# Order of the sync engine's input prefetch and denominator traffic in the first attention layer's pipeline step

A Trainium2 kernel in raw Bass, reviewed for correctness before it was run.

## The reference

~~~python
import numpy as np
import jax
import jax.numpy as jnp
def _softmax(x, axis=-1):
    return jax.nn.softmax(x, axis=axis)
def _gelu(x):
    return jax.nn.gelu(x, approximate=True)
def _silu(x):
    return jax.nn.silu(x)
def _sigmoid(x):
    return jax.nn.sigmoid(x)
def _layernorm(x, axis=-1, eps=1e-05):
    m = jnp.mean(x, axis=axis, keepdims=True)
    v = jnp.var(x, axis=axis, keepdims=True)
    return (x - m) / jnp.sqrt(v + eps)
def _scatter_add(tgt, idx, src, axis=0):
    return tgt.at[idx].add(src)
def _segment_sum(src, seg, n):
    return jax.ops.segment_sum(src, seg, n)
kernel_name = 'mk_cond_resid_d4_seqx_r4_d019be'
def setup_inputs(seed: int=0):
    np.random.seed(seed)
    _w = jnp.asarray
    def _rec_inputs():
        import jax
        import jax.numpy as jnp
        _rk = jax.random.key(seed)
        x = 7.22e-05 + 1 * jax.random.normal(jax.random.fold_in(_rk, 1), (16, 256, 512), jnp.float32)
        _lenS = 256 - jax.random.randint(jax.random.fold_in(_rk, 7), (16,), 0, max(1, 256 // 4) + 1, jnp.int32)
        _lenS2 = 256 - jax.random.randint(jax.random.fold_in(_rk, 8), (16,), 0, max(1, 256 // 4) + 1, jnp.int32)
        cond_2048 = jax.random.bernoulli(jax.random.fold_in(_rk, 11), 0.5063, (16, 512)).astype(jnp.float32)
        return (x, cond_2048)
    x, cond_2048 = _rec_inputs()
    def _L0_cond_setup():
        import jax, jax.numpy as jnp
        import numpy as np
        NH = 8
        NEG = -1e+30
        key = jax.random.key(seed)
        k1, k2, k3, k4 = jax.random.split(key, 4)
        B, D, T = (4, 256, 512)
        x = jax.random.normal(k1, (B, D, T), dtype=jnp.float32)
        mask = jax.random.randint(k2, (B, T), 0, 2).astype(jnp.float32)
        lim = float(np.sqrt(6.0 / (D + D)))
        Wq = jax.random.uniform(k3, (D, D), dtype=jnp.float32, minval=-lim, maxval=lim)
        Wo = jax.random.uniform(k4, (D, D), dtype=jnp.float32, minval=-lim, maxval=lim)
        return {'x': x, 'mask': mask, 'Wq': Wq, 'Wo': Wo}
    _L0_cond_all = _L0_cond_setup()
    _L0_cond_in = {k: v for k, v in _L0_cond_all.items() if k in ('Wq', 'Wo')}
    del _L0_cond_all
    def _L1_cond_setup():
        import jax, jax.numpy as jnp
        import numpy as np
        key = jax.random.key(seed)
        k1, k2 = jax.random.split(key)
        B, T, C, K = (4, 1024, 512, 4)
        x = jax.random.normal(k1, (B, T, C), dtype=jnp.float32)
        w = jax.random.normal(k2, (K, 1, C), dtype=jnp.float32) * 0.1
        return {'x': x, 'w': w}
    _L1_cond_all = _L1_cond_setup()
    _L1_cond_in = {k: v for k, v in _L1_cond_all.items() if k in ()}
    del _L1_cond_all
    def _L2_cond_setup():
        import jax, jax.numpy as jnp
        import numpy as np
        B, T, D = (16, 128, 512)
        key = jax.random.key(seed)
        k0, k1, k2, k3 = jax.random.split(key, 4)
        scale = 1.0 / np.sqrt(D)
        return {'initial_state': jax.random.normal(k0, (B, D), jnp.float32), 'inputs': jax.random.normal(k1, (B, T, D), jnp.float32), 'W_ih': jax.random.normal(k2, (D, 3 * D), jnp.float32) * scale, 'W_hh': jax.random.normal(k3, (D, 3 * D), jnp.float32) * scale, 'b_ih': jnp.zeros((3 * D,), jnp.float32), 'b_hh': jnp.zeros((3 * D,), jnp.float32)}
    _L2_cond_all = _L2_cond_setup()
    _L2_cond_in = {k: v for k, v in _L2_cond_all.items() if k in ('W_ih', 'W_hh', 'b_ih', 'b_hh')}
    del _L2_cond_all
    def _L3_cond_setup():
        import jax, jax.numpy as jnp
        import numpy as np
        import math
        D_MODEL = 256
        NUM_HEAD = 16
        NEG_INF = -1e+30
        key = jax.random.key(seed)
        k_x, k_m, k_q, k_k, k_v = jax.random.split(key, 5)
        B, C, T = (4, D_MODEL, 512)
        x = jax.random.normal(k_x, (B, C, T), dtype=jnp.float32)
        mask = (jax.random.uniform(k_m, (B, T)) < 0.9).astype(jnp.float32)
        limit = math.sqrt(6.0 / (C + C))
        Wq = jax.random.uniform(k_q, (C, C), minval=-limit, maxval=limit, dtype=jnp.float32)
        Wk = jax.random.uniform(k_k, (C, C), minval=-limit, maxval=limit, dtype=jnp.float32)
        Wv = jax.random.uniform(k_v, (C, C), minval=-limit, maxval=limit, dtype=jnp.float32)
        b = jnp.zeros((1,), dtype=jnp.float32)
        return {'x': x, 'mask': mask, 'Wq': Wq, 'Wk': Wk, 'Wv': Wv, 'b': b}
    _L3_cond_all = _L3_cond_setup()
    _L3_cond_in = {k: v for k, v in _L3_cond_all.items() if k in ('Wq', 'Wk', 'Wv', 'b')}
    del _L3_cond_all
    return {'x': x, 'cond_2048': cond_2048, 'L0_cond_Wq': _L0_cond_in['Wq'], 'L0_cond_Wo': _L0_cond_in['Wo'], 'L2_cond_W_ih': _L2_cond_in['W_ih'], 'L2_cond_W_hh': _L2_cond_in['W_hh'], 'L2_cond_b_ih': _L2_cond_in['b_ih'], 'L2_cond_b_hh': _L2_cond_in['b_hh'], 'L3_cond_Wq': _L3_cond_in['Wq'], 'L3_cond_Wk': _L3_cond_in['Wk'], 'L3_cond_Wv': _L3_cond_in['Wv'], 'L3_cond_b': _L3_cond_in['b']}
def reference(x, cond_2048, L0_cond_Wq, L0_cond_Wo, L2_cond_W_ih, L2_cond_W_hh, L2_cond_b_ih, L2_cond_b_hh, L3_cond_Wq, L3_cond_Wk, L3_cond_Wv, L3_cond_b):
    import jax
    import jax.numpy as jnp
    def _L0_cond_ref(x, mask, Wq, Wo):
        import jax, jax.numpy as jnp
        import numpy as np
        NH = 8
        NEG = -1e+30
        B, D, T = x.shape
        dk = D // NH
        scale = 1.0 / jnp.sqrt(jnp.asarray(dk, x.dtype))
        xt = jnp.transpose(x, (0, 2, 1))
        q = xt @ Wq.T
        qh = q.reshape(B, T, NH, dk).transpose(0, 2, 1, 3)
        scores = scale * jnp.einsum('bhqd,bhkd->bhqk', qh, qh)
        cmask = mask[:, None, None, :]
        rmask = mask[:, None, :, None]
        logits = (scores * cmask + (1.0 - cmask) * NEG) * rmask
        attn = jax.nn.softmax(logits, axis=-1)
        ctx = jnp.einsum('bhqk,bhkd->bhqd', attn, qh)
        ctx = ctx.transpose(0, 2, 1, 3).reshape(B, T, D)
        out = ctx @ Wo.T
        return jnp.transpose(out, (0, 2, 1))
    def _L1_cond_ref(x, w):
        import jax, jax.numpy as jnp
        import numpy as np
        K = w.shape[0]
        C = x.shape[-1]
        y = jax.lax.conv_general_dilated(x, w, window_strides=(1,), padding=[(K - 1, 0)], dimension_numbers=('NHC', 'HIO', 'NHC'), feature_group_count=C)
        return y
    def _L2_cond_ref(initial_state, inputs, W_ih, W_hh, b_ih, b_hh):
        import jax, jax.numpy as jnp
        import numpy as np
        B, T, D = (16, 128, 512)
        def cell(h, x):
            gi = x @ W_ih + b_ih
            gh = h @ W_hh + b_hh
            i_r, i_z, i_n = jnp.split(gi, 3, axis=-1)
            h_r, h_z, h_n = jnp.split(gh, 3, axis=-1)
            r = jax.nn.sigmoid(i_r + h_r)
            z = jax.nn.sigmoid(i_z + h_z)
            n = jnp.tanh(i_n + r * h_n)
            h_new = (1.0 - z) * n + z * h
            return (h_new, h_new)
        xs = jnp.swapaxes(inputs, 0, 1)
        _, hs = jax.lax.scan(cell, initial_state, xs)
        return jnp.swapaxes(hs, 0, 1)
    def _L3_cond_ref(x, mask, Wq, Wk, Wv, b):
        import jax, jax.numpy as jnp
        import numpy as np
        import math
        D_MODEL = 256
        NUM_HEAD = 16
        NEG_INF = -1e+30
        B, C, T = x.shape
        H = NUM_HEAD
        Dh = C // H
        def proj(W):
            y = jnp.einsum('oc,bct->bto', W, x)
            return y.reshape(B, T, H, Dh).transpose(0, 2, 1, 3)
        Q, K, V = (proj(Wq), proj(Wk), proj(Wv))
        att = jnp.einsum('bhqd,bhkd->bhqk', Q, K) * (1.0 / math.sqrt(Dh))
        att = att + b[0]
        m = mask[:, None, None, :]
        att = att * m + (1.0 - m) * NEG_INF
        att = jax.nn.softmax(att, axis=-1)
        y = jnp.einsum('bhqk,bhkd->bhqd', att, V)
        y = y.transpose(0, 2, 1, 3).reshape(B, T, C)
        return y.transpose(0, 2, 1)
    x = x + _L0_cond_ref(x, cond_2048, L0_cond_Wq, L0_cond_Wo)
    x = x + _L1_cond_ref(x, cond_2048[:, None, :])
    x = x + _L2_cond_ref(cond_2048, x, L2_cond_W_ih, L2_cond_W_hh, L2_cond_b_ih, L2_cond_b_hh)
    x = x + _L3_cond_ref(x, cond_2048, L3_cond_Wq, L3_cond_Wk, L3_cond_Wv, L3_cond_b)
    return x
_drawn_inputs = setup_inputs
def setup_inputs(seed=0):
    import zlib
    import numpy as np
    out = dict(_drawn_inputs(seed))
    spreads = {'L2_cond_b_ih': (0.0, 0.1), 'L2_cond_b_hh': (0.0, 0.289)}
    factors = {}
    for name, (base, spread) in spreads.items():
        noise = np.random.default_rng([zlib.crc32(name.encode()), seed]).standard_normal(out[name].shape)
        drawn = base * np.exp(spread * noise) if base else spread * noise
        out[name] = jnp.asarray(drawn.astype(out[name].dtype))
    for name, factor in factors.items():
        out[name] = (out[name] * factor).astype(out[name].dtype)
    return out
~~~

## The kernel before

This version passed the check below.

Parts that the change does not touch are left out, as marked.

~~~python
from contextlib import ExitStack
import math
import concourse.bass as bass
from concourse import mybir
F32 = mybir.dt.float32
BF16 = mybir.dt.bfloat16
F16 = mybir.dt.float16
ACT = mybir.ActivationFunctionType
ALU = mybir.AluOpType
AX_X = mybir.AxisListType.X
P = 128
B, C, T = 16, 256, 512
CC, TC = C // P, T // P
TAPS = 16
PAD = TAPS - 1
GATES = 3
NEG = -1e20
H0, D0 = 8, 32
H3, D3 = 16, 16
QW = 32
GH = 4
LAST = B - 1
REGION = 2 * 4 * H0 * T
CW = 32
CHUNKS = C // CW
UNIT = 2.0 ** 11
def wait(eng, sem, value):
    if not (isinstance(value, int) and value <= 0):
        eng.wait_ge(sem, value)
def keep_busy(pe, g, out, n):
    for _ in range(n):
        pe.matmul(out[:, 0:P], g.ident[:, :], g.ident[:, :], start=True, stop=True)
class Counts:
    def __init__(self, eng, s, pairs):
        self.s, self.made = s, None
        if not isinstance(s, int):
            self.made = {p: eng.snap(eng.to_reg(p[0] * s + p[1])) for p in pairs}
    def __call__(self, k, c):
        return k * self.s + c if self.made is None else self.made[k, c]
def active(s, off):
    return not isinstance(s, int) or 0 <= s + off <= LAST
def pipeline(eng, step, last):
    for s in range(-2, last + 1):
        step(s, s % 2)
class Ring:
# ... lines 46 to 54 left out
    def free(self, eng, s, n):
        m = n
        while True:
            m -= 1
            if m < 0:
                m, s = len(self.tasks) - 1, s - 1
            if isinstance(s, int) and s < -2:
                return
            _, kind, idx, off, per = self.tasks[m]
# ... lines 64 to 87 left out
def setup_part(nc, g):
    with ExitStack() as ctx:
        sb = lambda name, shape, dt: ctx.enter_context(nc.sbuf_tensor(name, shape, dt))
        sem = lambda name: ctx.enter_context(nc.semaphore(name))
# ... lines 92 to 116 left out
            for slot, (rows, gate) in enumerate(((bias_sum, 0), (bias_f[0], 2), (bias_f[1], 2), (bias_sum, 1))):
                sp.dma_start(g.bias_dram[slot:slot + 1, :], rows[gate:gate + 1, :]).then_inc(bias_stored, 16)
            sp.wait_ge(unit_set, 1)
            sp.dma_start(g.unit, unit_sb[:, :]).then_inc(unit_stored, 16)
            sp.wait_ge(rows_stored, 16)
            sp.wait_ge(bias_stored, 64)
            sp.wait_ge(unit_stored, 16)
        @block.gpsimd
        def _(pool):
            pool.memset(g.ident[:, :], 0.0).then_inc(zeroed, 1)
            pool.wait_ge(zeroed, 1)
            pool.affine_select(out=g.ident[:, :], in_=g.ident[:, :], compare_op=ALU.not_equal, fill=1.0,
                               base=0, pattern=[[-1, P]], channel_multiplier=1).then_inc(ident_ready, 1)
            pool.wait_ge(ident_ready, 1)
            pool.memset(unit_sb[:, :], UNIT).then_inc(unit_set, 1)
        @block.tensor
        def _(pe):
            pe.wait_ge(ident_ready, 1)
            pe.wait_ge(loaded, 16)
            for k in range(TC):
                last = pe.transpose(g.bank[0][:, k * TAPS:(k + 1) * TAPS], cond_sb[:, k * P:(k + 1) * P],
                                    g.ident[0:B, 0:B])
            last.then_inc(condT_ready, 1)
        @block.vector
        def _(dve):
            dve.wait_ge(loaded, 16)
            count = [0]
            def link(ins):
                count[0] += 1
                ins.then_inc(chain, 1)
                dve.wait_ge(chain, count[0])
            link(dve.tensor_scalar(inv_sb[:, :], cond_sb[:, :], -1.0, 1.0, ALU.mult, ALU.add))
            link(dve.tensor_scalar(rows_sb[:, :], inv_sb[:, :], NEG * math.sqrt(D0), None, ALU.mult))
            dve.wait_ge(condT_ready, 1)
            dve.tensor_copy(g.condT[:, :, :].rearrange("p k b -> p (k b)"), g.bank[0][:, 0:TC * TAPS])\
               .then_inc(rows_ready, 1)
            dve.wait_ge(bias_loaded, 32)
            dve.tensor_tensor(bias_sum[:, :], bias_f[0][:, :], bias_f[1][:, :], ALU.add).then_inc(bias_ready, 1)
def l0_part(nc, g):
    scale = 1.0 / math.sqrt(D0)
    SLOTS = 16
    AT = {"mtb": 1, "q1": 3, "v1": 5, "mta": 10, "q0": 11, "v0": 13, "out": 15, "reciprocal": 7, "sums": 10}
    SCALE = (11, 13)
    SEGS = 8
    NPART = 4
    with ExitStack() as ctx:
        sb = lambda name, shape, dt: ctx.enter_context(nc.sbuf_tensor(name, shape, dt))
        sem = lambda name: ctx.enter_context(nc.semaphore("l0_" + name))
        probs = sb("l0_probs", [P, 8, 2, T], F32)
        spare = Arena(g.region[:, 4 * TC * TC * GATES * P:])
        xin = spare.take([P, CC, T], F32)
        xres = sb("l0_xres", [P, CC, T], F32)
        mask_bc = Arena(g.region[:, REGION - 2 * T:]).take([P, T], F32)
        qu = spare.take([P, T], F32)
        kq = sb("l0_kq", [P, 2, CC, T], F32)
        v_sb = sb("l0_v", [P, 2, TC, C], F32)
        wq = sb("l0_wq", [P, CC, C], F32)
        wo = sb("l0_wo", [P, CC, C], F32)
        maxes = sb("l0_maxes", [P, 2, TC, GH], F32)
        rest = sb("l0_max_rest", [P, TC, GH], F32)
        spread = sb("l0_max_spread", [P, 2, TC, GH, QW], BF16)
        max_rows = sb("l0_max_rows", [P, 2, T], BF16)
        key_rows = sb("l0_key_rows", [P, 2, T], BF16)
        ctx_sb = sb("l0_ctx", [P, 2, CC, T], F32)
        den_sb = sb("l0_den", [P, T], F32)
        den_c = sb("l0_den_c", [P, H0 * T // P], F32)
        rden_bc = sb("l0_rden", [P, T], F32)
        ones = sb("l0_ones", [P, QW], F32)
        ident_b = sb("l0_ident", [P, P], BF16)
        tiny = sb("l0_tiny", [P, 1], F32)
        w_raw = xres
        pairs, o_ps, d_ps = g.exp_ps + [g.bank45], g.bank[6], g.bank[7]
        w_loaded, w_turned, w_taken = sem("w_loaded"), sem("w_turned"), sem("w_taken")
        rows_set, ones_ready, spread_set, ident_set = sem("rows_set"), sem("ones_ready"), sem("spread_set"), sem("ident_set")
        pad_set = sem("pad_set")
        x_loaded, xres_loaded, mask_loaded, keys_loaded = (
            sem("x_loaded"), sem("xres_loaded"), sem("mask_loaded"), sem("keys_loaded"))
        den_stored, den_read, rden_stored, rden_loaded = (
            sem("den_stored"), sem("den_read"), sem("rden_stored"), sem("rden_loaded"))
        kinds = ("st", "max", "q0", "q1", "v0", "v1", "mta", "mtb", "out")
        ready = {k: sem(k + "_ready") for k in kinds}
        taken = {k: sem(k + "_taken") for k in kinds}
        kq_done = [sem("kq0_done"), sem("kq1_done")]
        o_done, d_done, added = sem("o_done"), sem("d_done"), sem("added")
        split_chain, split_done, masks_set = sem("split_chain"), sem("split_done"), [sem("masks_lo_set"), sem("masks_hi_set")]
        o_taken, d_taken = sem("o_taken"), sem("d_taken")
        recip_done, ctx_ready = sem("recip_done"), sem("ctx_ready")
        conv_done = sem("conv_done")
        order = []
        for slot in range(SLOTS):
            order += [(slot, "st", slot, 0, 16), (slot, "max", slot, 1, 16)]
            for kind, off in (("mtb", 0), ("q1", 1), ("v1", 1), ("mta", 1), ("q0", 2), ("v0", 2), ("out", -1)):
                if AT[kind] == slot:
                    order.append((slot, kind, 0, off, 1))
        assert len(order) % len(pairs) == 0
        tasks = Ring(order, taken, pairs)
        block = ctx.enter_context(nc.Block())
        def max_tile(slot):
            return slot // 8, slot % 8 // 2, 1 - slot % 2
        @block.sync
        def _(sp):
            def load_x(b):
                sp.dma_start(xin[:, :, :], g.x[bass.ds(b, 1)].rearrange("o (c p) t -> p (o c) t", c=CC)).then_inc(x_loaded, 16)
            def load_mask(b):
                sp.dma_start(mask_bc[:, :], g.cond[bass.ds(b, 1), :].broadcast_to([P, T])).then_inc(mask_loaded, 16)
            def load_keys(b, par):
                sp.dma_start(key_rows[3:P:QW, par, :], g.rows[0, bass.ds(b, 1), :].broadcast_to([GH, T])).then_inc(keys_loaded, 16)
            def store_den(grp, count):
                wait(sp, d_taken, count)
                sp.dma_start(g.den_dram[GH * grp:GH * grp + GH, :], den_sb[0:P:QW, :]).then_inc(den_stored, 16)
            def load_rden(grp, count):
                wait(sp, ctx_ready, count)
                for j in range(GH):
                    sp.dma_start(rden_bc[QW * j:QW * j + QW, :],
                                 g.rden_dram[GH * grp + j:GH * grp + j + 1, :].broadcast_to([QW, T]))\
                      .then_inc(rden_loaded, 16)
            load_x(0)
            for n, w in enumerate((g.l0_wq, g.l0_wo)):
                sp.dma_start(w_raw[:, n, :].rearrange("p (m c) -> p m c", m=CC),
                             w.rearrange("(m p) c -> p m c", m=CC)).then_inc(w_loaded, 16)
            load_mask(0)
            sp.wait_ge(rows_set, 1)
            load_keys(0, 0)
            PAIRS = [(1, -1), (1, 0), (1, 1), (1, 2), (2, -2), (2, -1), (2, 0), (2, 1), (16, 0), (32, 0), (128, -128)]
            def step(s, par):
                if isinstance(s, int) and s > LAST:
                    wait(sp, ready["out"], s - 1)
                    sp.dma_start(xres[:, :, :], g.x[s - 1:s].rearrange("o (c p) t -> p (o c) t", c=CC)).then_inc(xres_loaded, 16)
                    return
                n = Counts(sp, s, PAIRS)
                if active(s, -1):
                    store_den(1, n(2, 0))
                    wait(sp, den_stored, n(32, 0))
                    sp.dma_start(den_c[:, :], g.den_dram[0:H0, :].rearrange("h (a n) -> (h a) n", n=H0 * T // P))\
                      .then_inc(den_read, 16)
                    wait(sp, recip_done, n(1, 0))
                    wait(sp, rden_loaded, n(128, -128))
                    sp.dma_start(g.rden_dram[0:H0, :].rearrange("h (a n) -> (h a) n", n=H0 * T // P), den_c[:, :])\
                      .then_inc(rden_stored, 16)
                    wait(sp, rden_stored, n(16, 0))
                    load_rden(0, n(2, -2))
                    wait(sp, ready["out"], n(1, -1))
                    if isinstance(s, int) and s == 1:
                        sp.wait_ge(w_turned, 2)
                    sp.dma_start(xres[:, :, :], g.x[bass.ds(s - 1, 1)].rearrange("o (c p) t -> p (o c) t", c=CC))\
                      .then_inc(xres_loaded, 16)
                if active(s, 1):
                    wait(sp, ready["st"], n(16, 0))
                if active(s, 2) and not (isinstance(s, int) and s == -2):
                    wait(sp, ready["q1"], n(1, 2))
                    load_x(s + 2)
                    wait(sp, kq_done[1], n(1, 2))
                    load_mask(s + 2)
                if active(s, 1) and not (isinstance(s, int) and s == -1):
                    load_keys(s + 1, 1 - par)
                if active(s, -1):
                    load_rden(1, n(2, -1))
                if active(s, 0) and not (isinstance(s, int) and s == LAST):
                    store_den(0, n(2, 1))
            pipeline(sp, step, LAST + 1)
        def sums_made(s, seg, hp):
            return 12 * s + 6 * (seg // 4) + 2 * (seg % 4 - 1) + hp + 1
        @block.gpsimd
        def _(pool):
            pool.memset(g.x1[:, :, :, 0:PAD], 0.0).then_inc(pad_set, 1)
            def set_masks(half, kind, b):
                count = b
                if not isinstance(b, int):
                    count = pool.snap(pool.to_reg(b))
                wait(pool, ready[kind], count)
                if not isinstance(b, int):
                    b = pool.snap(pool.to_reg(count + 0))
                pool.tensor_copy(spread[:, half, :, :, 3:4],
                                 g.condT[:, :, bass.ds(b, 1)].rearrange("p k (o u) -> p k o u", u=1).broadcast_to([P, TC, GH, 1]))\
                    .then_inc(masks_set[half], 1)
            def add_tiles(s, seg, hp):
                own, before = 2 * (seg % 4) + hp, 2 * (seg % 4 - 1) + hp
                wait(pool, o_done, SEGS * s + seg + 1)
                if seg % 4 > 1:
                    wait(pool, added, sums_made(s, seg - 1, hp))
                pool.tensor_tensor(probs[:, own, :, :], probs[:, own, :, :], probs[:, before, :, :], ALU.add).then_inc(added, 1)
            def step(s, par):
                if active(s, 1):
                    set_masks(0, "mta", s + 1)
                    set_masks(1, "mtb", s + 1)
                if active(s, 0) and s != LAST:
                    for seg in range(SEGS):
                        for hp in range(2 if seg % 4 else 0):
                            add_tiles(s, seg, hp)
            pool.wait_ge(spread_set, 1)
            pipeline(pool, step, LAST + 1)
        @block.scalar
        def _(act):
            def evac_max(half, kind, b):
                wait(act, ready[kind], b + 1)
                wait(act, ready["st"], 16 * b - 8 * (1 - half))
                act.activation(max_rows[:, half, :], tasks.bank_of(kind)[:, 0, :].bitcast(BF16)[:, 0:T], ACT.Copy)\
                   .then_inc(taken[kind], 1)
            def evac_q(idx, kind, b):
                wait(act, ready[kind], b + 1)
                wait(act, kq_done[1 - idx], b + idx)
                wait(act, ready["v1" if idx == 0 else "v0"], b + idx)
                act.activation(qu[:, :], tasks.bank_of(kind)[:, 0, :], ACT.Copy).then_inc(taken[kind], 1)
            def evac_v(idx, kind, b, par):
                wait(act, ready[kind], b + 1)
                wait(act, o_done, SEGS * (b - 2) + 4 * (idx + 1))
                act.activation(v_sb[:, par, :, idx * P:idx * P + P],
                               tasks.bank_of(kind)[:, 0, :].rearrange("p (k o) -> p k o", k=TC), ACT.Copy)\
                   .then_inc(taken[kind], 1)
            def load_gru_weights(n):
                if n < 2 * TC * GATES:
                    which, k, slot = n // (TC * GATES), n // GATES % TC, n % GATES
                    w, dram, gate = gru_weights(g)[which], (g.l2_wi, g.l2_wh)[which], (0, 2, 1)[slot]
                    act.dma_start(w[:, k, slot, :], dram[k * P:k * P + P, gate * T:gate * T + T]).then_inc(g.gru_w_loaded, 16)
            def load_gru_biases(j):
                act.wait_ge(kq_done[1], B)
                for slot in range(4):
                    rows = bass.AP(tensor=g.bias_dram.tensor, offset=g.bias_dram.offset + slot * T + j * QW,
                                   ap=[[0, QW], [P, TC], [1, QW]])
                    act.dma_start(g.gru_bias[QW * j:QW * j + QW, slot, :].rearrange("p (c f) -> p c f", c=TC), rows)\
                       .then_inc(g.gru_bias_loaded, 16)
            def evac_sums(s, par, grp):
                wait(act, o_done, SEGS * s + 4 * (grp + 1))
                wait(act, ready["out"], s - 1)
                act.activation(ctx_sb[:, par, grp, :], o_ps[:, :], ACT.Copy).then_inc(o_taken, 1)
            def evac_den(s, grp):
                wait(act, d_done, 2 * s + grp + 1)
                wait(act, den_stored, 16 * (2 * s + grp))
                act.activation(den_sb[:, :], d_ps[:, :], ACT.Copy).then_inc(d_taken, 1)
            def step(s, par):
                for slot in range(SLOTS):
                    seg, hp = slot // 2, slot % 2
                    if active(s, 0):
                        if s == LAST and seg >= 4:
                            wait(act, d_done, 2 * s + seg // 2 - 1)
                        elif seg % 4 == 3:
                            wait(act, d_done, 2 * s + seg // 4)
                        else:
                            wait(act, added, sums_made(s if seg >= 4 else s - 1, (seg + 4) % 8 + 1, hp))
                        wait(act, ready["st"], 16 * s + slot + 1)
                        act.activation(probs[:, 2 * (seg % 4) + hp, :, :], tasks.bank_of("st", slot)[:, :, :], ACT.Exp, scale=scale)\
                           .then_inc(taken["st"], 1)
                    if isinstance(s, int) and s in (0, 1):
                        load_gru_weights(SLOTS * s + slot)
                    if isinstance(s, int) and s == LAST and slot in (3, 5, 7, 11):
                        load_gru_biases((3, 5, 7, 11).index(slot))
                    if slot == 1 and active(s, -1):
                        evac_sums(s - 1, 1 - par, 1)
                    if slot == 4 and active(s, -1) and s <= LAST:
                        evac_den(s - 1, 1)
                    if slot == AT["mtb"] and active(s, 0):
                        evac_max(1, "mtb", s)
                    if slot == AT["q1"] and active(s, 1):
                        evac_q(1, "q1", s + 1)
                    if slot == AT["v1"] and active(s, 1):
                        evac_v(1, "v1", s + 1, 1 - par)
                    if slot == AT["mta"] and active(s, 1):
                        evac_max(0, "mta", s + 1)
                    if slot == AT["sums"] - 1 and active(s, 0):
                        evac_sums(s, par, 0)
                    if slot == 12 and active(s, 0) and s != LAST:
                        evac_den(s, 0)
                    if slot == AT["q0"] and active(s, 2):
                        evac_q(0, "q0", s + 2)
                    if slot == AT["v0"] and active(s, 2):
                        evac_v(0, "v0", s + 2, par)
                    if slot == AT["out"] and active(s, -1):
                        wait(act, ready["out"], s)
                        act.activation(g.x1[:, :, bass.ds(s - 1, 1), PAD:],
                                       tasks.bank_of("out")[:, :, :].rearrange("p i (k o c) -> p (i k) o c", k=2, o=1), ACT.Copy)\
                           .then_inc(taken["out"], 1)
            pipeline(act, step, LAST + 1)
            act.wait_ge(ones_ready, 1)
            act.activation(tiny[:, :], ones[:, 0:1], ACT.Sigmoid)
        @block.vector
        def _(dve):
            dve.memset(key_rows[:, :, :], -1.0).then_inc(rows_set, 1)
            dve.memset(spread[:, :, :, :, :], 0.0).then_inc(spread_set, 1)
            dve.memset(ones[:, :], 1.0).then_inc(ones_ready, 1)
            dve.tensor_copy(ident_b[:, :], g.ident[:, :]).then_inc(ident_set, 1)
            dve.wait_ge(w_turned, 1)
            dve.tensor_copy(wq[:, :, :].rearrange("p c o -> p (c o)"), g.bank[0][:, :]).then_inc(w_taken, 1)
            dve.wait_ge(w_turned, 2)
            dve.tensor_copy(wo[:, :, :].rearrange("p c o -> p (c o)"), g.bank[1][:, :]).then_inc(w_taken, 1)
            def split(half, kind, b):
# ... lines 402 to 416 left out
            CONV = TAPS * TC
# ... lines 418 to 442 left out
            def step(s, par):
                for slot in range(SLOTS):
                    if active(s, 1):
# ... lines 446 to 451 left out
                        if slot % 8 == 7:
                            split(half, "mtb" if half else "mta", s + 1)
                    for kind, idx, off in (("q1", 1, 1), ("q0", 0, 2)):
                        if slot == AT[kind] and active(s, off):
                            b = s + off
                            wait(dve, taken[kind], b + 1)
                            wait(dve, mask_loaded, 16 * (b + 1))
                            wait(dve, ready["st"], 16 * (b - 2) + 8 * (idx + 1))
                            dve.tensor_tensor(kq[:, par if idx == 0 else 1 - par, idx, :], qu[:, :], mask_bc[:, :], ALU.mult)\
                               .then_inc(kq_done[idx], 1)
                    if isinstance(s, int) and (s, slot) in ((LAST, 10), (LAST + 1, 2)):
                        invert_last(s - LAST)
                    if isinstance(s, int) and (s, slot) in ((LAST, 14), (LAST + 1, 2)):
                        scale_last(s - LAST)
                    if isinstance(s, int) and s > LAST:
                        conv_early(SLOTS * (s - LAST) + slot)
                        continue
# ... lines 469 to 471 left out
                    if slot in SCALE and active(s, -1):
# ... lines 473 to 475 left out
                        dve.tensor_tensor(ctx_sb[:, 1 - par, grp, :], ctx_sb[:, 1 - par, grp, :], rden_bc[:, :], ALU.mult)\
                           .then_inc(ctx_ready, 1)
                    if isinstance(s, int) and s >= LAST:
                        conv_early(SLOTS * (s - LAST) + slot)
            pipeline(dve, step, LAST + 1)
# ... lines 481 to 484 left out
        def _(pe):
# ... lines 486 to 497 left out
            def products(s, par, slot):
                seg, hp = slot // 2, slot % 2
                grp, kt = seg // 4, seg % 4
                half, qt, mp = max_tile(slot)
                at = {kind: next(n for n, t in enumerate(tasks.tasks) if t[1] == kind and t[2] == slot) for kind in ("st", "max")}
                if active(s, 0):
                    if slot % 8 == 0:
                        wait(pe, taken["mtb" if grp else "mta"], s + 1)
                        wait(pe, keys_loaded, 16 * (s + 1))
                    tasks.free(pe, s, at["st"])
                    for i in range(2):
                        row = QW * (2 * hp + i)
                        pe.matmul(tasks.bank(at["st"])[:, i, :], key_rows[row:row + NPART, par, kt * P:kt * P + P],
                                  max_rows[row:row + NPART, grp, :], start=True, stop=False)
                if active(s, 1):
                    if slot % 8 == 0:
                        wait(pe, kq_done[half], s + 2)
                    tasks.free(pe, s, at["max"])
                    for i in range(2):
# ... lines 517 to 520 left out
                if active(s, 0):
                    for i in range(2):
                        rows = slice(QW * (2 * hp + i), QW * (2 * hp + i) + QW)
                        last = pe.matmul(tasks.bank(at["st"])[:, i, :], kq[rows, par, grp, kt * P:kt * P + P], kq[rows, par, grp, :],
                                         start=False, stop=True)
                    last.then_inc(ready["st"], 1)
            def weighted_sums(s, par, seg):
                grp, kt = seg // 4, seg % 4
                wait(pe, taken["st"], 16 * s + 2 * seg + 2)
                if kt == 0:
                    wait(pe, taken["v1" if grp else "v0"], s + 1)
# ... lines 532 to 543 left out
            def denominators_last(n):
                grp = n // 2
                if n % 2 == 0:
                    pe.wait_ge(d_taken, 2 * LAST + grp)
                pe.wait_ge(taken["st"], 16 * LAST + 4 * n + 4)
                for seg in (2 * n, 2 * n + 1):
                    for j in range(GH):
# ... lines 551 to 553 left out
            def task(s, par, n, kind):
                out = tasks.bank(n)
                if kind in ("q0", "q1"):
                    idx, b = (0, s + 2) if kind == "q0" else (1, s + 1)
                    wait(pe, x_loaded, 16 * (b + 1))
# ... lines 559 to 561 left out
                if kind in ("v0", "v1"):
                    q, b = ("q0", s + 2) if kind == "v0" else ("q1", s + 1)
                    wait(pe, taken[q], b + 1)
                    for kt in range(TC):
# ... lines 566 to 586 left out
            def step(s, par):
                for slot in range(SLOTS):
                    products(s, par, slot)
                    if isinstance(s, int) and s == -1:
                        keep_busy(pe, g, o_ps, 2)
                    if isinstance(s, int) and s > LAST and slot == AT["out"]:
                        pe.wait_ge(o_taken, 2 * B)
                        keep_busy(pe, g, o_ps, 20)
                    for n, (_, kind, idx, off, per) in tasks.at(slot):
                        if kind not in ("st", "max") and active(s, off):
                            tasks.free(pe, s, n)
                            task(s, par, n, kind)
# ... lines 599 to 618 left out
def gru_part(nc, g):
    G2 = 2 * P
    HALF = B
    SWAP = [(i + HALF) % QW for i in range(QW)]
    with ExitStack() as ctx:
        sb = lambda name, shape, dt: ctx.enter_context(nc.sbuf_tensor(name, shape, dt))
        sem = lambda name: ctx.enter_context(nc.semaphore("gru_" + name))
# ... lines 626 to 643 left out
        N = C
        PAIRS = CW // 2
        CONV = (TAPS - 1) * TC
# ... lines 647 to 655 left out
        def _(pool):
# ... lines 657 to 660 left out
            def add(t, p):
                q = 1 - p
                if isinstance(t, int):
                    wait(pool, hT_ready, 2 * t + 2)
                else:
# ... lines 666 to 676 left out
            def chunk(n, last=False):
                for q in range(PAIRS):
                    if q == PAIRS - 1 and not last:
                        pool.wait_ge(conv_done, CONV * (n + 1))
                    pair_steps(PAIRS * n + q, q % 2, not (last and q == PAIRS - 1), last and q == 0)
            pool.tensor_copy(x_st[:, 0, :, :, :], first_chunk(g)[:, :, :, 0:2].rearrange("p k b t -> p k t b")).then_inc(x_ready, 1)
            pool.memset(hT[:, :, :, :], 0.0).then_inc(hT0_ready, 1)
# ... lines 684 to 698 left out
        def _(pe):
            pe.wait_ge(g.gru_w_loaded, 16 * 2 * TC * GATES)
            def feed(pair, par, gate, ks):
                out = (r_ps[par], n_ps[par], z_ps[par])[gate]
                if 0 in ks:
                    if gate == 0:
                        wait(pe, x_ready, pair + 1)
                    if not (isinstance(pair, int) and pair < 2):
                        wait(pe, biased, GATES * (pair - 2) + gate + 1)
                for k in ks:
# ... lines 709 to 742 left out
        def _(act):
# ... lines 744 to 752 left out
            def step(pair, par, more=None):
                for p in range(2):
# ... lines 755 to 763 left out
                    act.activation(z_sb[:, :], z_ps[par][:, 0:P], ACT.Sigmoid).then_inc(z_done, 1)
                    if p == 0 and more is not None:
                        begin(*more)
                if not (isinstance(pair, int) and pair + 2 >= N // 2):
                    prefill(par, 2 * pair + 2)
            def chunk(n, last=False):
                for q in range(PAIRS):
                    step(PAIRS * n + q, q % 2, (n + 2, q // 2) if q % 2 and q < 2 * TC and not last else None)
            act.wait_ge(copied, 2)
            for tt in range(TC):
# ... lines 774 to 779 left out
        def _(dve):
# ... lines 781 to 799 left out
            def step(pair, par, taps, after=()):
                gates = n_ps[par]
                for p in range(2):
# ... lines 803 to 808 left out
                    dve.tensor_tensor(a_ps[:, 0:P], gates[:, 0:P], m_sb[:, :], ALU.add).then_inc(a_done, 1)
                    if not (isinstance(t, int) and t == 0):
                        dve.stream_shuffle(h_swap[:, :], h_sb[:, :], SWAP).then_inc(swap_done, 1)
                    wait(dve, n_done, t + 1)
# ... lines 813 to 845 left out
def l3_part(nc, g):
    AUG = 3 * D3
    KMAX, KALL = AUG + 4, AUG + 7
    HALF = P // 2
    TOP, LOW = 2.0 ** 9, 65504.0
    SLOTS = 32
    SEGS = 16
    GROUPS, HH = H3 // GH, H3 // 2
    LOADS = 6
    AT = {("xn", 0): ((2, 2),), ("mtb", 0): ((4, 0),), ("xn", 1): ((6, 2),), ("q", 0): ((8, 2), (10, 2)), ("q", 1): ((12, 2), (14, 2)),
# ... lines 856 to 858 left out
    LAST_OUT = [(LAST, 11), (LAST, 19), (LAST, 27), (LAST + 1, 1)]
    FIRST = 4
    VW = D3 + 1
    DEN = H3 * T // P
    PLACES = (((0, 2), (1,)), ((0, 1), (2,)))
    STORES = 3
    with ExitStack() as ctx:
        sb = lambda name, shape, dt: ctx.enter_context(nc.sbuf_tensor(name, shape, dt))
        sem = lambda name: ctx.enter_context(nc.semaphore("l3_" + name))
# ... lines 868 to 924 left out
        PER = {"xn": 2, "q": 2, "k": 2, "v": 2, "mta": 1, "mtb": 1}
        def tile_at(slot):
            return (slot - FIRST) % SLOTS, 0 if slot < FIRST else 1
        def parts_at(slot):
            return [(kind, idx, part, part == len(AT[kind, idx]) - 1, off) for kind, idx in AT
                    for part, (at, off) in enumerate(AT[kind, idx]) if at == slot]
        order = [entry for slot in range(SLOTS) for entry in ((slot, "st", slot, 0, SLOTS), (slot, "max", *tile_at(slot), SLOTS))]
        taken["st"] = exp_done
        ring = Ring(order, taken, pairs, [n % 3 for n in range(2 * SLOTS - 1)] + [1])
        first_parts = sorted((AT[kind, idx][0], kind, idx) for kind, idx in AT)
# ... lines 935 to 937 left out
        def _(sp):
# ... lines 939 to 999 left out
            L = 16 * LOADS
            PAIRS = [(1, 0), (1, 2), (16, 0), (2, 2), (2, 3), (2, 4), (2, 5), (2, 6), (L, L), (L, 2 * L), (16, 16), (32, 32),
# ... lines 1002 to 1034 left out
            def step(s, par):
                if isinstance(s, int) and s >= LAST:
                    if s == LAST:
                        last_step(s, par)
# ... lines 1039 to 1117 left out
        def _(pool):
# ... lines 1119 to 1146 left out
            def step(s, par):
                if isinstance(s, int) and s > LAST:
                    return
                if active(s, 0):
# ... lines 1151 to 1223 left out
        def _(dve):
# ... lines 1225 to 1243 left out
            def step(s, par):
                for slot in range(SLOTS):
# ... lines 1246 to 1248 left out
                    for idx in range(CC):
                        if AT["k", idx][-1][0] == slot and active(s, 2):
# ... lines 1251 to 1253 left out
                            dve.scalar_tensor_tensor(out=kq[0][:, idx, :], in0=task_ps[:, :], scalar=factors[:, 0:1], in1=mask_bc[:, :],
                                                     op0=ALU.mult, op1=ALU.mult).then_inc(taken["k"], 1)
                    if isinstance(s, int) and (s, slot) in LAST_OUT:
                        finish_last(LAST_OUT.index((s, slot)))
                    if slot == RECIPROCAL and active(s, -1) and not (isinstance(s, int) and s > LAST):
                        wait(dve, den_read, 16 * s)
                        dve.reciprocal(den_c[:, :], den_c[:, :]).then_inc(recip_done, 1)
# ... lines 1261 to 1308 left out
        def _(pe):
# ... lines 1310 to 1353 left out
            def maxima(s, par, slot):
                tile, off = tile_at(slot)
                h, qt = tile // TC, tile % TC
                of = par if off == 0 else 1 - par
                if isinstance(s, int) and s == -1 and tile == 0:
                    keep_busy(pe, g, g.bank[4], 48)
                if tile % 16 == 0:
# ... lines 1361 to 1401 left out
            def step(s, par):
                for slot in range(SLOTS):
# ... lines 1404 to 1410 left out
                    if slot % 2:
# ... lines 1412 to 1414 left out
                        if seg < 0 and active(s, -1):
                            weighted_sums(s - 1, 1 - par, SEGS - 1)
                    if isinstance(s, int) and (s, slot) in LAST_OUT:
                        spread_den(LAST_OUT.index((s, slot)))
            pipeline(pe, step, LAST + 1)
def build(nc, x, cond, l0_wq, l0_wo, l2_wi, l2_wh, l2_bi, l2_bh, l3_wq, l3_wk, l3_wv, l3_b, out):
# ... lines 1421 to 1425 left out
    dram = lambda name, shape, dt: nc.dram_tensor(name, shape, dt, kind="Internal").ap()
# ... lines 1427 to 1435 left out
    with ExitStack() as ctx:
        g.region = ctx.enter_context(nc.sbuf_tensor("region", [P, REGION], BF16))
        g.gru_w_loaded = ctx.enter_context(nc.semaphore("gru_w_loaded"))
        g.l3_w_loaded = ctx.enter_context(nc.semaphore("l3_w_loaded"))
        g.gru_bias_loaded = ctx.enter_context(nc.semaphore("gru_bias_loaded"))
        g.gru_bias = Arena(g.region[:, REGION - 2 * 4 * P:]).take([P, 4, P], F32)
        g.ident = ctx.enter_context(nc.sbuf_tensor("ident", [P, P], F32))
        g.condT = ctx.enter_context(nc.sbuf_tensor("condT", [P, TC, B], F32))
        g.xmax = ctx.enter_context(nc.sbuf_tensor("xmax", [P, CHUNKS, TC], F32))
        g.early = ctx.enter_context(nc.sbuf_tensor("x1", [P, 2 * TC * B * (PAD + C)], BF16))
        g.x1 = g.early[:, :].bitcast(F32).rearrange("p (k b c) -> p k b c", k=TC, b=B)
        g.exp_ps = [ctx.enter_context(nc.psum_tensor(f"exp_ps{i}", [P, 2, T], F32)) for i in range(2)]
        g.bank = [g.exp_ps[i // 2][:, i % 2, :] for i in range(4)]
        g.bank45 = ctx.enter_context(nc.psum_tensor("bank45", [P, 2, T], F32))
        g.bank += [g.bank45[:, i, :] for i in range(2)]
        g.bank += [ctx.enter_context(nc.psum_tensor(f"bank{i}", [P, T], F32))[:, :] for i in range(6, 8)]
        setup_part(nc, g)
        l0_part(nc, g)
        g.xT = ctx.enter_context(nc.sbuf_tensor("xT", [P, TC, B, C], F32))
        gru_part(nc, g)
        l3_part(nc, g)
_INS = ["x", "cond_2048", "L0_cond_Wq", "L0_cond_Wo", "L2_cond_W_ih", "L2_cond_W_hh", "L2_cond_b_ih", "L2_cond_b_hh",
        "L3_cond_Wq", "L3_cond_Wk", "L3_cond_Wv", "L3_cond_b"]
def kernel(**inputs):
# ... lines 1460 to 1464 left out
    for name in _INS:
        a = np.ascontiguousarray(inputs[name])
        arrays[f"in_{name}"] = a
        args.append(nc.dram_tensor(f"in_{name}", a.shape, mybir.dt.from_np(a.dtype), kind="ExternalInput").ap())
    args.append(nc.dram_tensor("out_0", (B, C, T), F32, kind="ExternalOutput").ap())
# ... lines 1470 to 1473 left out
~~~

## The change

In each step of the first attention layer, the sync queue now issues the loads of the next `x`, mask and key-row data before it starts the softmax-denominator round trip through DRAM. Previously those loads waited behind two DRAM bounces, the reciprocal and the residual load. Moving them up should bring `x` for batch `s + 2` in well before its `q0` projection at slot 11. The waits that protect each buffer move together with its load.

~~~diff
--- before.py
+++ after.py
@@ -243,8 +243,17 @@
                     wait(sp, ready["out"], s - 1)
                     sp.dma_start(xres[:, :, :], g.x[s - 1:s].rearrange("o (c p) t -> p (o c) t", c=CC)).then_inc(xres_loaded, 16)
                     return
                 n = Counts(sp, s, PAIRS)
+                if active(s, 1):
+                    wait(sp, ready["st"], n(16, 0))
+                if active(s, 2) and not (isinstance(s, int) and s == -2):
+                    wait(sp, ready["q1"], n(1, 2))
+                    load_x(s + 2)
+                    wait(sp, kq_done[1], n(1, 2))
+                    load_mask(s + 2)
+                if active(s, 1) and not (isinstance(s, int) and s == -1):
+                    load_keys(s + 1, 1 - par)
                 if active(s, -1):
                     store_den(1, n(2, 0))
                     wait(sp, den_stored, n(32, 0))
                     sp.dma_start(den_c[:, :], g.den_dram[0:H0, :].rearrange("h (a n) -> (h a) n", n=H0 * T // P))\
@@ -259,17 +268,8 @@
                     if isinstance(s, int) and s == 1:
                         sp.wait_ge(w_turned, 2)
                     sp.dma_start(xres[:, :, :], g.x[bass.ds(s - 1, 1)].rearrange("o (c p) t -> p (o c) t", c=CC))\
                       .then_inc(xres_loaded, 16)
-                if active(s, 1):
-                    wait(sp, ready["st"], n(16, 0))
-                if active(s, 2) and not (isinstance(s, int) and s == -2):
-                    wait(sp, ready["q1"], n(1, 2))
-                    load_x(s + 2)
-                    wait(sp, kq_done[1], n(1, 2))
-                    load_mask(s + 2)
-                if active(s, 1) and not (isinstance(s, int) and s == -1):
-                    load_keys(s + 1, 1 - par)
                 if active(s, -1):
                     load_rden(1, n(2, -1))
                 if active(s, 0) and not (isinstance(s, int) and s == LAST):
                     store_den(0, n(2, 1))
~~~

## The check

The check is the build for the chip, then a run in the instruction-level simulator with its race detector on. The run must end, and the outputs must be finite and agree with the reference within bounds. The ways it can end:

A. it passes
B. a data race: two accesses to the same memory (SBUF, PSUM or DRAM) that nothing orders, a PSUM bank conflict among them
C. a semaphore race: a wait that different increments can meet, or an increment or clear that is not ordered with a wait and can change what the wait sees
D. deadlock or hang: instructions wait on each other for ever, whether the build finds the cycle, the simulator stops, or the run times out
E. NaN or inf turns up in an output or on the way
F. wrong values: finite, but they differ from the reference by more than the check allows
G. a read of memory that was never written or still holds another tile's data, or an access out of bounds
H. the build refuses the kernel: no space, an operand or instruction that the hardware rules do not allow, or a check of the builder such as low-precision accumulation
I. the chip stops the program with an error

## The review, before the run

`pipeline` calls `step` with Python ints from -2 to 16, so each count can be worked out. Only the order of SP's instructions changes. The risks are a cycle of waits, and orderings that SP's old program order gave for free.

**Deadlock.**
- In step s, SP first waits `ready["st"] >= 16s`, then `ready["q1"] >= s+2` and `kq_done[1] >= s+2`. These come from slot 3 of step s.
- `d_taken >= 2s` comes from `evac_den(s - 1, 1)` at ACT slot 4, and the reciprocal is at DVE slot 7.
- In the visible code, slots 0 to 3 need only SP's step s-1 loads: keys s, `x` s+1 and mask s+1. The new order follows the slots, so no cycle appears.

**`xin`.** `load_x(s+2)` follows `ready["q1"] >= s+2`, so both projections of batch s+1 have finished reading. PE's `x_loaded` wait for the previous load precedes that increment. Safe.

**`mask_bc`.** `load_mask(s+2)` follows `kq_done[1] >= s+2`. `q1` is the last reader of a batch's mask, and it waited for the previous `mask_loaded`. Safe.

**Denominator path.** `den_stored`, `recip_done`, `rden_stored`, `rden_loaded`, `ctx_ready` and `ready["out"]` keep their explicit waits and relative order. `w_turned` still guards `xres` at s = 1. Safe.

**`key_rows` bytes.** `load_keys(s+1, 1-par)` overwrites the half read in step s-1. `ready["st"] >= 16s` covers all those reads. No data race on the buffer.

**`keys_loaded` as a count.** This deserves the least trust. PE runs `wait(pe, keys_loaded, 16 * (s + 1))` at slots 0 and 8. The slot 0 wait means "keys 0..s have landed" only if SP cannot issue load s+1 before load s is known complete.

- For s = 0..13, SP reaches `load_keys(s + 1, ...)` after `ready["q1"] >= s+2`. PE makes that increment at slot 3 of step s, after its slot 0 wait. Load s is therefore known complete. The slot 8 wait is redundant by then.
- For s = 14, `active(14, 2)` is false because 16 > `LAST`, so both the `q1` and `kq_done[1]` waits vanish. Only `ready["st"] >= 224` remains, and it is met by the last product of step 13.
- PE first waits for load 14 (`keys_loaded >= 240`) at slot 0 of step 14, after that product. No other visible wait proves load 14 complete.
- SP therefore issues load 15 with load 14 possibly outstanding on the same semaphore. Loads 0..13 give 224, load 14 takes it to 240 and load 15 to 256. Increments from either can satisfy PE's 240.

In the old order, step 14 first ran `store_den(1, n(2, 0))`, waiting `d_taken >= 28`. That value comes from ACT slot 4 of step 14, through PE's denominators in that step, behind PE's slot 0 keys wait. The move loses exactly that edge, for one trip.

Being on the same queue does not restore it. The Trainium skill's page "DMA: Bandwidth & Descriptors" says completion is not FIFO per issuing engine. It also says two in-flight DMAs sharing a semaphore can satisfy an earlier wait too soon. These loads have four rows on each side. By its rule they use at most four engines, and HWDGE posts at least 12 of the 16 at once. Two issues could give 224 + 24 = 248 with no row landed.

In simulated time load 14 probably landed a step earlier, so values would likely be right. A detector that works by ordering should still object. If it treats one queue's DMAs as completing in order, the version passes.

**Shapes, dtypes, numerics, first writes.** Unchanged. `load_keys(0, 0)` still waits `rows_set`.

Chances: A 24%, B 4%, C 66%, D 2%, E 0.5%, F 2%, G 0.5%, H 0.5%, I 0.5%.

Forecast: C

## The result

The version failed with a semaphore race.

~~~text
SemaphoreRace: PE (I-7343) waits for semaphore $127 l0_keys_loaded >= 240, which can be met by SP (I-469) (incremented it to 240) and also by SP (I-493) (incremented it to 256): on hardware the wait may pass after either.
~~~

## The repair

A later version passed the same check. Against the failing version:

~~~diff
--- before.py
+++ after.py
@@ -238,43 +238,43 @@
             sp.wait_ge(rows_set, 1)
             load_keys(0, 0)
             PAIRS = [(1, -1), (1, 0), (1, 1), (1, 2), (2, -2), (2, -1), (2, 0), (2, 1), (16, 0), (32, 0), (128, -128)]
             def step(s, par):
                 if isinstance(s, int) and s > LAST:
                     wait(sp, ready["out"], s - 1)
                     sp.dma_start(xres[:, :, :], g.x[s - 1:s].rearrange("o (c p) t -> p (o c) t", c=CC)).then_inc(xres_loaded, 16)
                     return
                 n = Counts(sp, s, PAIRS)
-                if active(s, 1):
-                    wait(sp, ready["st"], n(16, 0))
                 if active(s, 2) and not (isinstance(s, int) and s == -2):
                     wait(sp, ready["q1"], n(1, 2))
                     load_x(s + 2)
                     wait(sp, kq_done[1], n(1, 2))
                     load_mask(s + 2)
-                if active(s, 1) and not (isinstance(s, int) and s == -1):
-                    load_keys(s + 1, 1 - par)
                 if active(s, -1):
                     store_den(1, n(2, 0))
                     wait(sp, den_stored, n(32, 0))
                     sp.dma_start(den_c[:, :], g.den_dram[0:H0, :].rearrange("h (a n) -> (h a) n", n=H0 * T // P))\
                       .then_inc(den_read, 16)
                     wait(sp, recip_done, n(1, 0))
                     wait(sp, rden_loaded, n(128, -128))
                     sp.dma_start(g.rden_dram[0:H0, :].rearrange("h (a n) -> (h a) n", n=H0 * T // P), den_c[:, :])\
                       .then_inc(rden_stored, 16)
                     wait(sp, rden_stored, n(16, 0))
                     load_rden(0, n(2, -2))
                     wait(sp, ready["out"], n(1, -1))
                     if isinstance(s, int) and s == 1:
                         sp.wait_ge(w_turned, 2)
                     sp.dma_start(xres[:, :, :], g.x[bass.ds(s - 1, 1)].rearrange("o (c p) t -> p (o c) t", c=CC))\
                       .then_inc(xres_loaded, 16)
+                if active(s, 1):
+                    wait(sp, ready["st"], n(16, 0))
+                if active(s, 1) and not (isinstance(s, int) and s == -1):
+                    load_keys(s + 1, 1 - par)
                 if active(s, -1):
                     load_rden(1, n(2, -1))
                 if active(s, 0) and not (isinstance(s, int) and s == LAST):
                     store_den(0, n(2, 1))
             pipeline(sp, step, LAST + 1)
         def sums_made(s, seg, hp):
             return 12 * s + 6 * (seg // 4) + 2 * (seg % 4 - 1) + hp + 1
         @block.gpsimd
         def _(pool):
~~~

## Which parts matter

Each of these was run through the same check:

- only the part of the repair at lines 247 to 248 (from `if active(s, 1):`) of the failing version: failed with a data race ("RaceCondition: Single-core race (core 0) / WRITE(l0_key_rows) without proper synchronization with prior op READ(l0_key_rows) which is PE instruction #2456, but this WRITE is only synchronized with PE instructions through #2451. The current op is SDMA packets on HWDGE queue of SP (qSPDynamicHW) engines 0,1,2,3 (#228 on engine 0). / Prior Instruction I-7274 :  PE Matmult wait:S[l0_q0_taken]>=16 out=[dt.float32@exp_ps1_set:[[1024, 128], [1, 512]]] in=[dt.bfloat16@l0_max_rows_set+66048:[[1024, 4], [1, 512]], dt.bfloat16@l0_key_rows_set+66304:[[1024, 4], [1, ")
- only the part of the repair at lines 254 to 255 (from `if active(s, 1) and not (isinstance(s, int) and s == -1):`) of the failing version: deadlocked ("DeadlockException: Deadlock detected! / simulate(): machine quiescent with 6 timeline(s) still parked — deadlock: /   core 0 I-1169: parked on SemWait { wait: SyncWait { sync_type: semaphore, id: 132, ant_name: Some("l0_st_ready"), wait_mode: sem_ge_imm, wait_value: Some(17), wait_reg: None }, receive_overhead_ns: 8 }")
- only the part of the repair at lines 272 to 272 (from `if active(s, -1):`) of the failing version: failed with a data race ("RaceCondition: Single-core race (core 0) / WRITE(l0_key_rows) without proper synchronization with prior op WRITE(l0_key_rows) that updates l0_keys_loaded to 32, but this WRITE only waited on l0_keys_loaded >= 16. Both are SDMA packets (numbered per (queue, engine) ring, over the whole run, in the order their producers registered them): prior is packets on HWDGE queue of SP (qSPDynamicHW) engines 0,1,2,3 (#18 on engine 0); current is packets on HWDGE queue of SP (qSPDynamicHW) engines 0,1,2,3 (#19 on engine 0): same ring (engine 0), but no packet from #18")
- the repair without its part at lines 247 to 248 (from `if active(s, 1):`) of the failing version: passed the check
- the repair without its part at lines 254 to 255 (from `if active(s, 1) and not (isinstance(s, int) and s == -1):`) of the failing version: failed with a data race ("RaceCondition: Single-core race (core 0) / WRITE(l0_key_rows) without proper synchronization with prior op WRITE(l0_key_rows) that updates l0_keys_loaded to 32, but this WRITE only waited on l0_keys_loaded >= 16. Both are SDMA packets (numbered per (queue, engine) ring, over the whole run, in the order their producers registered them): prior is packets on HWDGE queue of SP (qSPDynamicHW) engines 0,1,2,3 (#18 on engine 0); current is packets on HWDGE queue of SP (qSPDynamicHW) engines 0,1,2,3 (#19 on engine 0): same ring (engine 0), but no packet from #18")
- the repair without its part at lines 272 to 272 (from `if active(s, -1):`) of the failing version: deadlocked ("DeadlockException: Deadlock detected! / simulate(): machine quiescent with 6 timeline(s) still parked — deadlock: /   core 0 I-1155: parked on SemWait { wait: SyncWait { sync_type: semaphore, id: 132, ant_name: Some("l0_st_ready"), wait_mode: sem_ge_imm, wait_value: Some(17), wait_reg: None }, receive_overhead_ns: 8 }")

## Why

SP issued the last key-row load with no wait behind it, its own or through another engine, on `l0_keys_loaded` reaching 240. The failing order in `step` is `wait(sp, ready["st"], n(16, 0))`, then the block guarded by `active(s, 2)`, then `load_keys(s + 1, 1 - par)`, all ahead of `store_den(1, n(2, 0))`.

**The count.** Each load adds 16 to `l0_keys_loaded`, so loads 0 to 14 make 240 and load 15 makes 256. PE waits `16 * (s + 1)`, which is 240 only in step 14. SP issues load 14 in step 13 and load 15 in step 14. These are the two increments the tool names. PE waits for 240 at slot 0 and again at slot 8. The message does not say which of the two I-7343 is.

**Why only this trip.** For s = 0 to 13 the `active(s, 2)` block holds SP until `ready["q1"] >= s + 2`. PE makes that increment at slot 3 of step s, after its slot 0 keys wait. At s = 14, s + 2 is 16, above `LAST`, and the block is skipped. What remains is `ready["st"] >= 224`, met by the last product of step 13. PE's first wait for load 14 comes later, so load 15 may be issued before PE has observed 240.

**What the old order gave.**
- `store_den(1, n(2, 0))` waits `d_taken >= 28` in step 14.
- ACT makes that increment in `evac_den(13, 1)` at slot 4 of step 14.
- In ACT's own order it follows the `Exp` wait `ready["st"] >= 16*14 + 4 + 1 = 229`.
- PE's 229th product follows its slot 0 keys wait.

With `load_keys` behind `store_den`, load 15 cannot be issued until PE has passed 240.

**The repair.** The cure is moving `load_keys`: removing it at lines 254 to 255 and inserting it at line 272. This restores a real order, so it does not merely silence the check. The runs show that both halves are needed:
- Removing the early load with nothing inserted deadlocks. Only load 0 is ever issued. PE's slot 0 wait in step 1 needs 32, and it precedes the first product of that step. ACT's `Exp` at slot 0 of step 1 needs `ready["st"] >= 17`, the value in the message. The increment is missing; this is no cycle.
- Inserting the later load while the early one stays issues each of loads 1 to 15 twice. The message reports a write not ordered after the one that takes the count to 32, having waited only for 16. Omitting lines 254 to 255 from the repair gives the same message.

Removing the early `ready["st"]` wait at lines 247 to 248 has nothing to do with the cure, since the repair passes without that part. Applied alone it makes things worse, because load 15 may then overwrite key rows still being read. The read named there waits `l0_q0_taken >= 16`, so it follows the sixteenth `q0`, issued in step 13. Load 15 overwrites the half that step 13 reads.

The `load_x` and `load_mask` lines stay early in the passing version, so hoisting them is not at fault.

**Not settled.** By the code, the later `ready["st"]` wait also looks redundant: `q1` covers s = 0 to 13 and `d_taken >= 28` covers s = 14. A version with the late `load_keys` and neither `ready["st"]` wait was not run. No run shows stale data or a wrong output from the failing version.

## On a chip

In general the pattern can do harm: the skill page on DMA reports that two DMAs in flight on one semaphore let a wait pass on trn2 before the earlier data had landed. Here it probably would not, because in step 13 SP issues `store_den(1, 26)` after load 14 and waits `den_stored >= 416`. By that page's rules the four-row store uses the lowest four engines, the tool's messages put the key loads on engines 0 to 3, and an engine's semaphore write lands after its earlier writes; this is inferred, not run.

## The review in hindsight

The forecast was right, and the race it described is the one reported, values 240 and 256 included. The deciding step was to evaluate the guards at the end of the loop: "For s = 14, `active(14, 2)` is false because 16 > `LAST`, so both the `q1` and `kq_done[1]` waits vanish." It then asked what had ordered that trip before and found `d_taken >= 28`.

One step was too strong. "No other visible wait proves load 14 complete" and "Two issues could give 224 + 24 = 248 with no row landed" skip SP's wait `den_stored >= 416` in step 13, which falls between the two issues. By the same DMA page, a strongly ordered semaphore write on engines 0 to 3 should show that load 14 had landed. That weakens the claim for a chip but leaves the checker's objection standing, since the semaphore race was reported anyway.

The old edge was also traced "through PE's denominators in that step", whose lines are left out. ACT's `Exp` wait for 229 ahead of `evac_den` shows the edge in printed code.

## What to carry to other kernels

When a DMA is moved earlier in its issuing queue, list the waits it used to follow and ask which of them proved that the previous DMA on the same semaphore had been counted. Evaluate every guard at the last trips, because a conditional prefetch may carry that proof on all trips but the final one. A wait that protects the buffer need not protect the count: here `ready["st"]` covered the reads of `key_rows`, yet the semaphore still raced.
